# A change to a kernel

A Trainium2 kernel in raw Bass. Each change is traced through the code before it is run; then its result is given, and at the end why.

## The inputs

The reference program's inputs, by name, type and shape:

~~~text
x: float32 [6250, 128]
src: int32 [206250]
dst: int32 [206250]
edge_type_9: int32 [206250]
L0_gnn_W: float32 [128, 128]
L0_gnn_b: float32 [128]
L1_gnn_W_msg: float32 [128, 128]
L1_gnn_b_msg: float32 [128]
L1_gnn_edge_embed: float32 [9, 128]
L1_gnn_W_ih: float32 [384, 128]
L1_gnn_W_hh: float32 [384, 128]
L1_gnn_b_ih: float32 [384]
L1_gnn_b_hh: float32 [384]
~~~

## The kernel

This version passes the check below. Parts that the changes do not touch are left out, as marked.

~~~python
import numpy as np
from contextlib import ExitStack, contextmanager
import concourse.bass as bass
from concourse import mybir
F32, F16, BF16, I32 = mybir.dt.float32, mybir.dt.float16, mybir.dt.bfloat16, mybir.dt.int32
ALU = mybir.AluOpType
ACT = mybir.ActivationFunctionType
AX = mybir.AxisListType.X
N, D, E, TYPES = 6250, 128, 206250, 9
LO = 125
BLOCKS = N // LO
EPS = 1e-5
P = slice(0, LO)
CB = 2
CH = CB * LO
CHUNKS = N // CH
WIN = 2
CHWIN = LO
EDGES_MAX = 128
EDGE = 3 * EDGES_MAX
TA, TB = 3, 3
SLOTS = BLOCKS + TB
WCOLS = WIN * SLOTS
BATCH = 25
# ... lines 25 to 29 left out
AHEAD = 3
RAW = 6
FRING = 6
PARTE = E // LO
# ... lines 34 to 37 left out
NOWHERE = 8191
STEPS = [(0, 1), (1, 3), (3, 8), (8, 14), (14, 20), (20, 25)]
MAXSTEP = 6
FIRSTHEADS = 13
MAGIC = 12582912.0
KEY = 1024
HSCALE = 4096.0
PARTS = [(0, 13), (13, 26), (26, 38), (38, BLOCKS)]
TBATCH = 10
XP = 5
XB = BLOCKS // XP
ON_ACT = 3
# ... lines 50 to 53 left out
heads_in weights_in emb_rows_in dst_in x_in0 x_in1 x_in2 x_in3 x_in4 ends_set ends_in
iotas consts consts0 headhots hist totals counted rows_i bias_parts later_in cand_in0 cand_in1 cand_in2 cand_in3 cand_in4 cand_in5 run_i
runs_in0 runs_in1 runs_in2 runs_in3 runs_in4 runs_in5
# ... lines 57 to 63 stand in the diff
Ghist Ghot Gerows Gturned0 Gturned1 Gsum_in0 Gsum_in1 Gadded0 Gadded1 Gindex Grows0 Grows1 Gsums
Gdiag Gacross Gsame Gproduct
Gaggr GpsX Gx1 Gpvar Gpstd Gpnm Gh1 GpsT Ghst GpsM Gtbs Gx1_kept Gh1T
Gmsg GpsRZ GpsN Grz Gnin Gnn Ghnew GpsO Gresult Gout Gv_chain
""".split()
class Chain:
    def __init__(self, eng, sem):
        self.eng, self.sem, self.base, self.k = eng, sem, 0, 0
    def did(self, ins):
        ins.then_inc(self.sem, 1)
        self.k += 1
        return ins
    def wait(self, but=0):
        self.eng.wait_ge(self.sem, self.base + self.k - but)
# ... lines 78 to 81 left out
        before = self.base + self.k
# ... lines 83 to 94 left out
def positive(eng, sem, value):
    if not isinstance(value, int) or value > 0:
        eng.wait_ge(sem, value)
def spread(a, shape):
    return a.unsqueeze(2).broadcast_to(shape)
def gnn(nc, x, edges, dst, dst_heads, w0t, b0, wmt, bm, emb, wiht, whht, bih, bhh, out):
    ctx = ExitStack()
    sems = {name: ctx.enter_context(nc.semaphore(name)) for name in SEMAPHORES}
    def sem(name):
        return sems[name]
    def sb(name, shape, dt):
        return ctx.enter_context(nc.sbuf_tensor(name, shape, dt))
    def dram(name, shape, dt):
        return nc.dram_tensor(name, shape, dt).ap()
    with ctx:
# ... lines 110 to 114 left out
        x_sb = sb("x_sb", [128, BLOCKS, D], F32)
        ring = sb("ring", [128, 2, SLOTS * CH], F16)
# ... lines 117 to 119 left out
        tabs = [sb(f"tab{k}", [128, TW], F16) for k in range(2)]
# ... lines 121 to 123 left out
        hot = work[:, :].bitcast(F16).rearrange("p (s k n) -> p s k n", s=HOTS, k=BATCH)
        lohot = hot[:, :, :, 0:128]
        combo = hot[:, :, :, 128:HOT]
        typehot = hot[:, :, :, LO - BLOCKS:HOT].rearrange("p s k (m h) -> p s k m h", h=SLOTS)[:, :, :, :, BLOCKS:SLOTS]
        raw = sb("raw", [128, RAW, EDGE], I32)
        raw_edge = raw[:, :, :].rearrange("p g (e k) -> p g k e", k=3)
        fields = sb("fields", [128, FRING, 4, EDGES_MAX], F16)
        F_TA, F_SMALL, F_LO, F_COL = range(4)
        temps = sb("temps", [128, AHEAD * EDGES_MAX], F32)
        temps_h = sb("temps_h", [128, 3, AHEAD * EDGES_MAX], F16)
        mch = sb("mch", [128, 2, 2, CHWIN, 2], F16)
        mch_s = sb("mch_s", [128, 2, 1 + WIN, CHWIN, TB], F16)
        iota_w = sb("iota_w", [128, WCOLS], F16)
        iota_lo = sb("iota_lo", [128, 128], F16)
        iota_row = sb("iota_row", [128, LO + 1], F16)
        iota_t = sb("iota_t", [128, 1 + WIN, TB], F16)
        ident = sb("ident", [128, 128], F32)
        identh = sb("identh", [128, 128], F16)
        nidenth = sb("nidenth", [128, 128], F16)
        ones = sb("ones", [128, 128], F32)
        onesh = sb("onesh", [128, 1], F16)
        iota_s = sb("iota_s", [128, CHUNKS + 1], F16)
# ... lines 146 to 174 left out
        epst = sb("epst", [128, 1], F32)
        w0_sb = sb("w0_sb", [128, D], F32)
        b0_sb = sb("b0_sb", [128, D], F32)
        wm_sb = sb("wm_sb", [128, D], F32)
        bm_sb = sb("bm_sb", [128, D], F32)
        wih_sb = sb("wih_sb", [128, 3 * D], F32)
        whh_sb = sb("whh_sb", [128, 3 * D], F32)
        bg_i = sb("bg_i", [128, 3], F32)
        bg_h = sb("bg_h", [128, 3], F32)
        bg = sb("bg", [128, 2], F32)
        gsc = sb("gsc", [128, D], F32)
        ginv = sb("ginv", [128, 1], F32)
        embs = sb("embs", [TYPES, D], F32)
        embh = sb("embh", [TYPES, 2, D], F16)
        xst = sb("xst", [128, XB, 6], F32)
        xmv = sb("xmv", [128, XB, 2], F32)
        pst = sb("pst", [128, CB, 6], F32)
# ... lines 192 to 197 stand in the diff
        junks = sb("junk", [128, 2 * JUNK, D], F16)
        junk, junk_sq = junks[:, 0:JUNK, :], junks[:, JUNK:2 * JUNK, :]
# ... lines 200 to 203 left out
        early = tabs[0][:, :].bitcast(F32)
        def carve(words, at, *shape):
            n = int(np.prod(shape))
            a = words[:, at:at + n]
            if len(shape) > 1:
                a = a.rearrange("p (a b) -> p a b", a=shape[0])
            return a, at + n
        below = early[:, 0:(MAXSTEP * CAND + 1) // 2].bitcast(F16)[:, 0:MAXSTEP * CAND]\
            .rearrange("p (g n) -> p g n", g=MAXSTEP)
        at = (MAXSTEP * CAND + 1) // 2
        emb_sb, at = carve(early, at, TYPES, D)
        sq, at = carve(early, at, D)
        gtmp, at = carve(early, at, D)
        embf, at = carve(early, at, D)
        embf = embf[0:TYPES, :]
        bias_high, at = carve(early, at, D)
# ... lines 220 to 233 stand in the diff
        psD = [ps[:, 4 + k, 0:CH] for k in range(2)]
        psX = ps[P, 6, 0:CB * D].rearrange("p (b f) -> p b f", f=D)
# ... lines 236 to 244 stand in the diff
        psTurn = ps[:, 7, 0:4 * CHWIN].rearrange("p (k w) -> p k w", k=4)
        psFlag = ps[0:1, 7, 508:509]
# ... lines 247 to 249 left out
        flat_e = ring32[:, 0:3 * PARTE]
        flat_i = flat_e.rearrange("p (n a) -> p n a", a=3).rearrange("p n a -> p a n")
        flat_f = ring32[:, 3 * PARTE:7 * PARTE].bitcast(F32).rearrange("p (a n) -> p a n", a=4)
# ... lines 253 to 256 left out
        rows_in, erows_in, diag, same, lower, sums, before = (cut(k, 128) for k in range(7))
# ... lines 258 to 264 left out
        Gx1s, at = carve(work, 2048, CB, D)
        Gh1s, at = carve(work, at, CB, D)
        Gtbs, at = carve(work, at, CB, D)
        Grz, at = carve(work, at, 2, CH)
        Gaggr, at = carve(work, at, CH)
        Ghst, at = carve(work, at, CH)
        Gmsgs, at = carve(work, at, CH)
        Gnin, at = carve(work, at, CH)
        Gnn, at = carve(work, at, CH)
        Ghnew, at = carve(work, at, CH)
        Gpm2, at = carve(work, at, CB)
        Gzero, at = carve(work, at, 128)
# ... lines 277 to 283 left out
        GpsRZ = ps[:, 2, :].rearrange("p (a n) -> p a n", a=2)[:, :, 0:CH]
        GpsN = ps[:, 3, :].rearrange("p (a n) -> p a n", a=2)[:, :, 0:CH]
        NE = LO
        sum_v = [sum_d[L][0:N, :].rearrange("(p b) f -> p b f", p=LO) for L in range(2)]
        def blocks(q):
            return slice(CB * q, CB * q + CB)
# ... lines 290 to 293 left out
        def chunk(m):
            return (CHUNKS - 2, CHUNKS - 1)[m] if m < 2 else m - 2
# ... lines 296 to 299 left out
        def load_x(eng, k):
            for rows in (slice(0, 112), slice(112, LO)):
                eng.dma_start(x_sb[rows, k * XB:(k + 1) * XB, :], x_v[rows, k * XB:(k + 1) * XB, :])\
                   .then_inc(sem(f"x_in{k}"), 16)
# ... lines 304 to 311 stand in the diff
            load_x(sp, 2)
            sp.wait_ge(sem("ends_set"), 1)
            sp.wait_ge(sem("run_i"), 1)
            sp.dma_start(run0[0:LO - 1, CHUNKS:CHUNKS + 1], run0[1:LO, 0:1], allow_slow_non_contiguous=True)\
# ... lines 316 to 319 left out
            for to, a in ((w0_sb, w0t), (wih_sb, wiht), (whh_sb, whht)):
                sp.dma_start(to[:, :], a).then_inc(sem("later_in"), 16)
            sp.wait_ge(sem("scaled"), 1)
            for k in range(TA):
                sp.dma_start(tabv[1][LO + k:LO + k + 1, 0:TB, :, :], embh[TB * k:TB * (k + 1), :, :])\
                  .then_inc(sem("emb_in"), 16)
        def sync_build(sp):
            for c in range(CHUNKS):
# ... lines 328 to 332 left out
                if c < CHUNKS - 2:
                    first = TB * CH
# ... lines 335 to 338 left out
                else:
                    sp.dma_start(ring[LO:128, par, 0:TB * CH], ring[LO:128, par, BLOCKS * CH:SLOTS * CH])\
                      .then_inc(sem("types_moved"), 16)
            for k in range(CHUNKS - 2, CHUNKS):
                sp.wait_ge(sem("hst"), k + 1)
# ... lines 344 to 350 stand in the diff
            q = chunk(m)
            sp.dma_start(out_v[:, blocks(q), :], x_sb[P, blocks(q), :]).then_inc(sem("out"), 16)
# ... lines 353 to 358 stand in the diff
            sp.wait_ge(sem("adj_out0"), 48 * 12)
            sp.wait_ge(sem("adj_out1"), 48 * 11)
            for m in range(2, CHUNKS):
                q, s = chunk(m), slot(m)
                for j, (a, b) in enumerate(PARTS):
                    sp.wait_ge(sem("used1"), 4 * (m - 2) + j + 1)
                    sp.wait_ge(sem("added"), 4 * (m - 2) + j + 1)
# ... lines 366 to 373 left out
        def gpsimd_main(gp):
# ... lines 375 to 379 left out
            gp.memset(ident[:, :], 0.0).then_inc(sem("consts0"), 1)
            gp.iota(thr[:, :], [[WIN, CHUNKS]], base=0, channel_multiplier=BLOCKS, allow_small_or_imprecise_dtypes=True)
            gp.iota(thr1[:, :], [[WIN, CHUNKS]], base=1, channel_multiplier=BLOCKS, allow_small_or_imprecise_dtypes=True)
            gp.memset(run0[:, CHUNKS:CHUNKS + 1], float(E)).then_inc(sem("ends_set"), 1)
# ... lines 384 to 407 left out
            def run_edges(g):
                gp.wait_ge(sem("run_i"), step_of(g) + 1)
                positive(gp, sem("fields"), g - RAW + 1)
# ... lines 411 to 422 left out
        def search_heads(v, ch):
# ... lines 424 to 437 left out
            for a, b in ((0, FIRSTHEADS), (FIRSTHEADS, HPART)):
                shape = [LO, b - a, (LO + 1) // 2, 2]
# ... lines 440 to 444 left out
            v.tensor_copy(totals[P, :], psCnt[:, CHUNKS:CHUNKS + 1].broadcast_to([LO, CHUNKS])).then_inc(sem("totals"), 1)
# ... lines 446 to 451 left out
        def search_runs(v, ch, m):
# ... lines 453 to 462 left out
            v.tensor_scalar(run_i[P, at], run0[P, at], 3.0, None, ALU.mult).then_inc(sem("run_i"), 1)
        def search_odd(v, ch, m):
            a, b = STEPS[m]
            at, n = slice(a, b), b - a
            ch.did(v.tensor_tensor(below[P, 0:n, :], cand[P, at, :], spread(thr1[P, at], [LO, n, CAND]), ALU.is_lt))
            ch.wait()
            ch.did(v.tensor_reduce(cnt1[P, at], below[P, 0:n, :], AX, ALU.add))
            ch.wait()
        def unpack_steps(v, ch, g, n):
            at, to = slice(g % RAW, g % RAW + n), slice(g % FRING, g % FRING + n)
            t_d = temps[P, 0:n * EDGES_MAX].rearrange("p (g e) -> p g e", g=n)
            t_c, t_n, t_t = (temps_h[P, k, 0:n * EDGES_MAX].rearrange("p (g e) -> p g e", g=n) for k in range(3))
            e_src, e_dst, e_typ = (raw_edge[P, at, k, :] for k in range(3))
            f_lo, f_col, f_ta, f_small = (fields[P, to, k, :] for k in (F_LO, F_COL, F_TA, F_SMALL))
            for k in range(n):
                v.wait_ge(sem(f"runs_in{(g + k) % RAW}"), 16 * ((g + k) // RAW + 1))
            positive(v, sem("turned"), g + n - FRING)
            ch.did(v.tensor_scalar(f_lo, e_src, 1.0 / BLOCKS, KEY + 0.5 / BLOCKS - 0.5, ALU.mult, ALU.add))
            ch.did(v.tensor_scalar(f_ta, e_typ, 1.0 / TB, KEY - 1.0 / TB, ALU.mult, ALU.add))
            ch.did(v.tensor_tensor(t_d, e_dst, spread(thr_key[P, g:g + n], [LO, n, EDGES_MAX]), ALU.subtract))
            done = ch.k
            yield
            ch.wait_to(done)
            ch.did(v.tensor_scalar(t_c, t_d, KEY - 1.0, float(KEY + WIN), ALU.max, ALU.min))
            done = ch.k
            yield
            ch.wait_to(done)
            ch.did(v.tensor_tensor(t_n, t_c, f_lo, ALU.subtract))
            ch.did(v.tensor_tensor(t_t, t_c, f_ta, ALU.subtract))
            ch.did(v.tensor_scalar(over[P, g:g + n].unsqueeze(2), t_c[:, :, EDGES_MAX - 1:EDGES_MAX], float(KEY + WIN),
                                   None, ALU.is_lt))
            done = ch.k
            yield
            ch.wait_to(done)
            ch.did(v.scalar_tensor_tensor(f_col, t_n, float(BLOCKS), e_src, ALU.mult, ALU.add))
            v.scalar_tensor_tensor(f_small, t_t, float(TB), e_typ, ALU.mult, ALU.add).then_inc(sem("fields"), n)
            yield
        def unpack(v, ch, g, n):
            for _ in unpack_steps(v, ch, g, n):
                pass
        def vector_prepare(v, ch):
            v.memset(epst[:, :], EPS)
            search_heads(v, ch)
            v.wait_ge(sem("weights_in"), 96)
            v.tensor_tensor(sq[:, :], wm_sb[:, :], wm_sb[:, :], ALU.mult).then_inc(sem("squares"), 1)
# ... lines 508 to 513 left out
        def split_bias(v, ch):
            ch.did(v.tensor_copy(b_parts[0:1, 0, :], b0_sb[0:1, :]))
            ch.did(v.tensor_copy(bias_high.bitcast(BF16)[:, 0:D], b0_sb[:, :]))
# ... lines 517 to 536 left out
        def row_stats(v, ch, k):
# ... lines 538 to 545 left out
            v.tensor_scalar(nmean[P, at], xmv[P, :, 0], -1.0, None, ALU.mult).then_inc(sem("stats0"), 1)
            v.tensor_scalar(xvar[P, at], xmv[P, :, 1], float(D), None, ALU.mult).then_inc(sem("stats0"), 1)
        def scale_weights(v, ch):
# ... lines 549 to 565 left out
            v.tensor_tensor(embh[:, 1, :], embf[:, :], embh[:, 0, :], ALU.subtract).then_inc(sem("scaled"), 1)
# ... lines 567 to 571 left out
        def scale_rows(v, ch):
# ... lines 573 to 585 left out
            v.tensor_tensor(a0[P, :], a0[P, :], degm[P, :], ALU.mult).then_inc(sem("a_square"), 1)
# ... lines 587 to 593 left out
            v.tensor_tensor(c0[P, :], nmean[P, :], a0[P, :], ALU.mult).then_inc(sem("scale0"), 1)
# ... lines 595 to 601 left out
        def split_rows(v, ch, t):
# ... lines 603 to 609 left out
            v.scalar_tensor_tensor(tabv[0][P, at, 1, :], h0[P, at, :], 0.0, tabv[0][P, at, 0, :], ALU.max,
                                   ALU.subtract).then_inc(sem("tab0"), 1)
        def onehots(v, ch, c, b):
# ... lines 613 to 628 left out
            for d in range(WIN):
                cols = slice(SLOTS * d, SLOTS * d + BLOCKS)
                ch.did(v.tensor_tensor(
# ... lines 632 to 634 left out
                    col2.unsqueeze(2).broadcast_to([128, BATCH, BLOCKS // 2, 2]), ALU.is_equal))
            ch.wait(but=WIN)
            v.tensor_tensor(typehot[:, s, :, :, :],
                            iota_t[:, :, :].unsqueeze(1).broadcast_to([128, BATCH, 1 + WIN, TB]),
                            mch_s[:, par, :, at, :].rearrange("p m k t -> p k m t"),
                            ALU.is_equal).then_inc(sem("onehot"), 1)
        def post0_x_vector(v, ch, k):
            v.wait_ge(sem("psX"), k + 1)
            v.tensor_tensor(x_sb[P, blocks(k), :], psX, x_sb[P, blocks(k), :], ALU.add).then_inc(sem("x1"), 1)
            v.wait_ge(sem("x1"), k + 1)
            for j in range(CB):
                ch.did(v.bn_stats(pst[P, j, :], x_sb[P, CB * k + j, :]))
            ch.wait()
            for j in range(CB):
                last = v.bn_aggr(pmv[P, j, :], pst[P, j, :])
# ... lines 650 to 658 stand in the diff
                    g = c + AHEAD + 1
                    steps = unpack_steps(v, ch, g, min(AHEAD, CHUNKS - g)) if g < CHUNKS else iter(())
                for b in range(BATCHES):
                    onehots(v, ch, c, b)
                    if c >= 2 and (BATCHES * (c - 2) + b) % AHEAD == 0:
# ... lines 664 to 692 left out
                if c == 1:
                    rows_vector(v, ch, 4)
                    split_rows(v, ch, 4)
                    unpack(v, ch, AHEAD, AHEAD)
            post0_x_vector(v, ch, CHUNKS - 2)
            post0_norm_vector(v, ch, CHUNKS - 2)
        def add_counts(v, m, j):
            a, b = (CH * k for k in PARTS[j])
            part, into = ring[P, slot(m), a:b], counted_n[P, a:b]
            if m >= 2:
                v.wait_ge(sem(f"load{slot(m)}_{j}"), 16 * (m // 2))
                v.wait_ge(sem("added"), 4 * (m - 1) + j + 1)
                v.tensor_tensor(into, into, part, ALU.add).then_inc(sem("added"), 1)
            elif m == 1:
                v.wait_ge(sem("added"), j + 1)
# ... lines 708 to 732 stand in the diff
            ch.wait()
        def compare_degrees(v, ch):
            ch.did(v.tensor_reduce(outdeg[P, :], counted_v[P, :, 0:32], AX, ALU.add))
            ch.did(v.tensor_reduce(flags[P, 0:1], over[P, :], AX, ALU.max))
            ch.did(v.tensor_scalar(flags[P, 3:4], flags[P, 3:4], float(CAND), None, ALU.is_ge))
# ... lines 738 to 743 left out
        def vector_layer1(v, ch):
# ... lines 745 to 747 left out
            post0_x_vector(v, ch, last)
            post0_norm_vector(v, ch, last)
# ... lines 750 to 755 stand in the diff
                parts = [divmod(i, 4) for i in range(counted, to)]
                counted = to
# ... lines 758 to 766 left out
            v.wait_ge(sem("added"), 4 * CHUNKS)
# ... lines 768 to 779 left out
        def turn_scalar_steps(act, g):
            par = g % 2
            act.wait_ge(sem("turned"), g + 1)
# ... lines 783 to 796 left out
        def evacuate(act, c, u):
# ... lines 798 to 801 left out
            to = lambda k, banks, m: adj[c % 2][:, :, k:k + banks * m].rearrange("p h (b x) -> p h b x", b=banks)
# ... lines 803 to 806 left out
            else:
                for b in range(2):
                    x = WIN * (BANKW if b == 0 else n - BANKW)
                    last = act.activation(to(WIN * (UNIT * u + BANKW * b), 1, x),
                                          ps[:, s + b:s + b + 1, 0:x * SLOTS].rearrange("p b (x h) -> p h b x", h=SLOTS),
                                          ACT.Copy)
                last.then_inc(sem("evac"), 1)
        def square(act, b):
            positive(act, sem("var0"), b - JUNK + 1)
            act.activation(junk_sq[P, b % JUNK, :], x_sb[P, b, :], ACT.Square, bias=nmean[P, b:b + 1],
                           accum_out=xvar[P, b:b + 1]).then_inc(sem("var0"), 1)
        def scaled_row(act, b):
            last = act.activation(h0[P, b, :], x_sb[P, b, :], ACT.Relu, bias=c0[P, b:b + 1], scale=a0[P, b:b + 1])
            if b % TBATCH == TBATCH - 1:
                last.then_inc(sem("h0"), 1)
        def post0_aggr_scalar(act, k):
            act.wait_ge(sem("used0"), k + 1)
            positive(act, sem("psX"), k)
            act.activation(by_block(aggr[:, :]), by_node(psD[k % 2]), ACT.Relu, scale=1.0 / HSCALE)\
# ... lines 826 to 832 stand in the diff
                post0_h1_half(act, k, j)
        def post0_h1_waits(act, k):
# ... lines 835 to 842 stand in the diff
            act.wait_ge(sem("psT"), k + 1)
            positive(act, sem("psM"), k)
            positive(act, sem("h1T_out"), 16 * k)
            act.activation(hst[:, :], psT, ACT.Copy).then_inc(sem("hst"), 1)
        def post0_high_scalar(act, k):
# ... lines 848 to 850 left out
            act.activation(tabv[1][P, blocks(k), 0, :], psM, ACT.Copy).then_inc(sem("tab_hi"), 1)
        def post0_low_scalar(act, k):
            act.wait_ge(sem("psF"), k + 1)
            act.activation(tabv[1][P, blocks(k), 1, :], psM, ACT.Copy).then_inc(sem("tab_lo"), 1)
# ... lines 855 to 861 left out
        def row_sums(act, k):
# ... lines 863 to 869 left out
            act.activation(nmean[P, at], xsum[P, at], ACT.Copy, scale=-1.0 / D).then_inc(sem("mean0"), 1)
# ... lines 871 to 874 left out
        def scalar_main(act):
# ... lines 876 to 880 left out
            act.activation(gsc[:, :], psB, ACT.Sqrt).then_inc(sem("wm_norm"), 1)
# ... lines 882 to 886 left out
            for c in range(CHUNKS):
                if c == 1:
                    act.wait_ge(sem("a_square"), 1)
                    act.activation(a0[P, :], a0[P, :], ACT.Sqrt).then_inc(sem("a_root"), 1)
# ... lines 891 to 933 left out
        def post1_message_scalar(act, m):
            act.wait_ge(sem("used1"), 4 * m + 4)
# ... lines 936 to 952 stand in the diff
            pe.wait_ge(sem("consts"), 1)
            for j in range(HPART):
                if j in (0, FIRSTHEADS):
                    pe.wait_ge(sem("headhots"), 1 if j == 0 else 2)
                last = pe.matmul(psCnt, headhot[P, j, 0:LO], below_head[P, j, :], start=j == 0, stop=False,
                                 skip_group_check=True)
            last.then_inc(sem("hist"), 1)
            pe.wait_ge(sem("totals"), 1)
            pe.matmul(psCnt[:, 0:CHUNKS], tri[P, P], totals[P, :], start=False, stop=True, skip_group_check=True)\
# ... lines 962 to 965 left out
        def turn_tensor(pe, g):
            pe.wait_ge(sem("fields"), g + 1)
# ... lines 968 to 970 left out
            last.then_inc(sem("turned"), 1)
# ... lines 972 to 992 left out
        def post0_x_tensor(pe, k):
# ... lines 994 to 998 left out
            for j in range(CB):
                pe.matmul(psX[:, j, :], aggr[:, LO * j:LO * (j + 1)], w0_sb[:, :], start=j == 0, stop=False,
                          skip_group_check=True)
# ... lines 1002 to 1008 left out
        def post0_table_tensor(pe, k):
            pe.wait_ge(sem("hst"), k + 1)
            for j in range(CB):
                last = pe.matmul(psM[:, j, :], hst[:, LO * j:LO * (j + 1)], wm_sb[:, :], start=j == 0, stop=False,
                                 skip_group_check=True)
            last.then_inc(sem("psM"), 1)
        def post0_low_tensor(pe, k):
            pe.wait_ge(sem("tab_hi"), k + 1)
            pe.matmul(psM, nidenth[P, P], tabv[1][P, blocks(k), 0, :], start=False, stop=True,
                      skip_group_check=True).then_inc(sem("psF"), 1)
        POST0 = {14: post0_x_tensor, 89: post0_turn_tensor, 104: post0_table_tensor}
        SENT = [0, 14, 38, 60, 80, 100]
        def tensor_build(pe):
            for c in range(CHUNKS):
                sent = 0
                for w in range(CHWIN):
# ... lines 1025 to 1038 left out
                    if c >= 2 and w >= 12:
# ... lines 1040 to 1043 left out
                        to = (SENT[1] * (k - 11) // (BATCH - 12) if b == 0 else
# ... lines 1045 to 1058 left out
            for a, b, post in zip((0, 16, 50, 60, 70), (16, 50, 60, 70, 100), steps + (None,)):
                product0(pe, CHUNKS - 1, a, b)
                if post:
# ... lines 1062 to 1085 stand in the diff
            pe.wait_ge(sem("types_moved"), 32)
            pe.wait_ge(sem("tab_lo"), CHUNKS - 1)
            for m in range(CHUNKS):
                bank = (CHUNKS + m) % 2
                if m:
                    positive(pe, sem("msg"), m - 1)
                else:
                    pe.wait_ge(sem("aggr"), CHUNKS - 1)
                for j, (a, b) in enumerate(PARTS):
                    if m >= 2:
                        pe.wait_ge(sem(f"load{slot(m)}_{j}"), 16 * (m // 2))
                    for h in range(a, b):
                        K = 128 if h < TB else LO
# ... lines 1099 to 1103 left out
                        if h == b - 1:
                            last.then_inc(sem("used1"), 1)
                        if m == 0 and h in LAST0:
# ... lines 1107 to 1118 stand in the diff
            sp.wait_ge(sem("Gtab_zero"), 1)
            zero = tabs[0][:, :].bitcast(F32)[P, 0:(N + LO) // LO * D // 3]
            for k in range(2):
# ... lines 1122 to 1128 left out
            def sums_in(L, n):
                positive(sp, sem(f"Gturned{L}"), n)
                sp.dma_start(sum_in[P, :, :], sum_v[L][:, blocks(n), :]).then_inc(sem(f"Gsum_in{L}"), 16)
            sp.wait_ge(sem("Gadded0"), 16 * PARTE)
            for n in range(CHUNKS):
                sums_in(0, n)
                sp.wait_ge(sem("Gtbs"), n + 1)
                sp.dma_start(table_v[:, blocks(n), :], Gtbs[P, :, :]).then_inc(sem("Gtable1_out"), 16)
            sp.wait_ge(sem("Gadded1"), 16 * PARTE)
            for n in range(CHUNKS):
                sums_in(1, n)
                sp.wait_ge(sem("Gresult"), n + 1)
                sp.dma_start(out_v[:, blocks(n), :], x_sb[P, blocks(n), :]).then_inc(sem("Gout"), 16)
            sp.wait_ge(sem("Gout"), 16 * CHUNKS)
        def general_scalar(act):
            act.wait_ge(sem("Gdeg"), 1)
            act.activation(a0[P, :], deg[P, :], ACT.Sqrt)
            act.activation(outdeg[P, :], xvar[P, :], ACT.Sqrt, bias=epst[P, :], scale=1.0 / D).then_inc(sem("Gdeg_root"), 1)
# ... lines 1147 to 1151 left out
            for n in range(CHUNKS):
                act.wait_ge(sem("Gturned0"), n + 1)
                positive(act, sem("GpsX"), n)
                act.activation(Gaggr, GpsD[n % 2], ACT.Relu).then_inc(sem("Gaggr"), 1)
                act.wait_ge(sem("Gpvar"), n + 1)
                act.activation(prs[P, :], pmv[P, :, 1], ACT.Sqrt, bias=epst[P, :]).then_inc(sem("Gpstd"), 1)
                act.wait_ge(sem("Gpnm"), n + 1)
                positive(act, sem("GpsT"), n)
                for j in range(CB):
                    last = act.activation(Gh1s[P, j, :], Gx1s[P, j, :], ACT.Relu, bias=pnm[P, j:j + 1],
                                          scale=prs[P, j:j + 1])
# ... lines 1163 to 1167 left out
            for n in range(CHUNKS):
                act.wait_ge(sem("Gturned1"), n + 1)
                positive(act, sem("GpsN"), n)
                act.activation(Gmsgs, GpsD[n % 2], ACT.Copy, scale=ginv[:, 0:1]).then_inc(sem("Gmsg"), 1)
                act.wait_ge(sem("GpsRZ"), n + 1)
# ... lines 1173 to 1177 left out
                act.activation(Gnn, Gnin, ACT.Tanh, bias=bg_i[:, 2:3]).then_inc(sem("Gnn"), 1)
        def general_gpsimd(gp):
# ... lines 1180 to 1189 left out
            for L in range(2):
# ... lines 1191 to 1194 left out
                def tile(t):
                    gp.wait_ge(sem("Gindex"), t + 1 + PARTE * L)
# ... lines 1197 to 1202 left out
                    gp.wait_ge(sem("Gsums"), t + 1 + PARTE * L)
# ... lines 1204 to 1207 left out
                if L == 0:
                    for n in range(CHUNKS):
                        gp.wait_ge(sem("Gx1"), n + 1)
                        gp.tensor_copy(x_sb[P, blocks(n), :], Gx1s[P, :, :]).then_inc(sem("Gx1_kept"), 1)
                        gp.wait_ge(sem("Ghst"), n + 1)
                        gp.tensor_copy(gh1T[:, CH * n:CH * (n + 1)], Ghst).then_inc(sem("Gh1T"), 1)
        def general_vector(v):
# ... lines 1215 to 1233 left out
            v.wait_ge(sem("Ghist"), PARTE + 2)
# ... lines 1235 to 1241 left out
            v.tensor_tensor(c0[P, :], nmean[P, :], outdeg[P, :], ALU.mult).then_inc(sem("Gdeg"), 1)
# ... lines 1243 to 1248 left out
            for L in range(2):
                def tile(t):
# ... lines 1251 to 1256 left out
                    v.wait_ge(sem("Gacross"), t + 1 + PARTE * L)
                    v.tensor_scalar(same[P, 0:NE], GpsA[P, 0:NE], dst_f[P, at], None, ALU.is_equal)\
                     .then_inc(sem("Gsame"), 1)
                    v.wait_ge(sem("Gsame"), t + 1 + PARTE * L)
# ... lines 1261 to 1268 left out
                    v.wait_ge(sem("Gproduct"), t + 1 + PARTE * L)
# ... lines 1270 to 1277 left out
        def general_post0_vector(v, ch, n):
# ... lines 1279 to 1281 left out
            v.tensor_tensor(Gx1s[P, :, :], GpsX, x_sb[P, blocks(n), :], ALU.add).then_inc(sem("Gx1"), 1)
# ... lines 1283 to 1297 left out
            v.scalar_tensor_tensor(pnm[P, :], pmv[P, :, 0], -0.5, prs[P, :], ALU.mult, ALU.mult).then_inc(sem("Gpnm"), 1)
# ... lines 1299 to 1302 left out
        def general_post1_vector(v, ch, n):
            if n == 0:
                v.wait_ge(sem("Gh1T"), CHUNKS)
            v.wait_ge(sem("GpsN"), n + 1)
# ... lines 1307 to 1309 left out
            v.tensor_tensor(Gnin, Gnin, GpsN[:, 0, :], ALU.add).then_inc(sem("Gnin"), 1)
# ... lines 1311 to 1318 left out
            v.tensor_tensor(x_sb[P, blocks(n), :], GpsM, x_sb[P, blocks(n), :], ALU.add).then_inc(sem("Gresult"), 1)
        def general_tensor(pe):
            pe.wait_ge(sem("Gtab_zero"), 1)
            zero = Gzero.bitcast(F16)
            pe.matmul(GpsHist, zero[P, 0:LO], zero[P, 0:BLOCKS], start=True, stop=False,
                      skip_group_check=True).then_inc(sem("Ghist"), 1)
            with pe.Fori(0, PARTE) as t:
                pe.wait_ge(sem("Ghot"), t + 1)
                pe.matmul(GpsHist, ghot[P, 0:LO], ghot[P, 128:128 + BLOCKS], start=False, stop=False,
                          skip_group_check=True).then_inc(sem("Ghist"), 1)
            pe.matmul(GpsHist, zero[P, 0:LO], zero[P, 0:BLOCKS], start=False, stop=True,
                      skip_group_check=True).then_inc(sem("Ghist"), 1)
            for L in range(2):
                def tile(t):
                    pe.wait_ge(sem("Gdiag"), t + 1 + PARTE * L)
                    pe.matmul(GpsA[0:NE, 0:NE], ones[0:NE, 0:NE], diag[0:NE, 0:NE], start=True, stop=True)\
                      .then_inc(sem("Gacross"), 1)
                    pe.wait_ge(sem("Gsame"), t + 1 + PARTE * L)
# ... lines 1337 to 1354 left out
        def general_post0_tensor(pe, n):
# ... lines 1356 to 1362 left out
            for j in range(CB):
                last = pe.transpose(GpsT[:, LO * j:LO * (j + 1)], Gh1s[P, j, :], ident[P, P])
# ... lines 1365 to 1370 left out
        def general_post1_tensor(pe, n):
            pe.wait_ge(sem("Gmsg"), n + 1)
            positive(pe, sem("Grz"), n)
            positive(pe, sem("Gnin"), n)
# ... lines 1375 to 1385 stand in the diff
            for j in range(CB):
                last = pe.transpose(GpsM[:, j, :], Ghnew[:, LO * j:LO * (j + 1)], ident[:, :])
# ... lines 1388 to 1412 left out
            ch = Chain(v, sem("v_chain"))
# ... lines 1414 to 1423 left out
def kernel(x, src, dst, edge_type_9, L0_gnn_W, L0_gnn_b, L1_gnn_W_msg, L1_gnn_b_msg, L1_gnn_edge_embed,
           L1_gnn_W_ih, L1_gnn_W_hh, L1_gnn_b_ih, L1_gnn_b_hh):
# ... lines 1426 to 1439 stand in the diff
            for n, a in arrays.items()]
    out = nc.dram_tensor("out", (N, D), F32, kind="ExternalOutput").ap()
# ... lines 1442 to 1444 left out
~~~

## The check

Each version is built for the chip and then run in the instruction-level simulator with its race detector on. The run must end, and the outputs must be finite and agree with the reference within bounds. A version can fail by a data race, a semaphore race, a deadlock, NaN or inf, wrong values, a read of memory that it has not written, or a refusal by the build. The simulator fills memory that was never written with NaN and refuses most reads of bytes that still belong to an earlier tile. The race detector takes semaphore waits and drains, with what follows from them, as order. Queue order serves between TensorE's matmuls and transposes, except in the row-tile case below; on another engine it does not order a compute instruction's write after an earlier compute instruction's read, whatever the distance. It also counts as data races, when nothing orders them, two engines on one PSUM bank and 32-partition quadrant, reads included; two matmuls from different row tiles of one tiling mode into one bank and quadrant; and two Pool instructions in which different Q7 cores both read or both write the same 16 partitions, the cores being counted from each operand's start partition. A wait on an engine's compute instruction covers its earlier compute instructions. Most reads of SBUF or PSUM bytes last written under another tensor's name are refused, padding included.

## Change 1, to the kernel above

~~~diff
--- before.py
+++ after.py
@@ -57,7 +57,7 @@
 squares sq_sum wm_norm stats0 scaled g_col emb_in sums0 mean0 var0 a_square a_root scale0 h0 tab0
 fields turned mch onehot built spent evac adj_out0 adj_out1 types_moved
 used0 aggr psX x1 pvar pstd pnm h1 psT hst psM tab_hi psF tab_lo h1T_out
-used1 added h1c_in0 h1c_in1 msg psRZ psN rz nin nn hnew psO result out
+used1 added h1c_in0 h1c_in1 msg psN rzin rz nin nn hnew h1n result out bias_rows
 load0_0 load0_1 load0_2 load0_3 load1_0 load1_1 load1_2 load1_3
 mismatch flag_sum flag_set v_chain
 Gflat_in Gx_in Gxb Gh0 Gdeg Gdeg_root Gconst Gtab_zero Gsum_zero Gemb_out Gh0_scaled Gtable_out Gtable1_out
@@ -192,6 +192,8 @@
         pmv = sb("pmv", [128, CB, 2], F32)
         prs = sb("prs", [128, CB], F32)
         pnm = sb("pnm", [128, CB], F32)
+        prs_n = sb("prs_n", [128, BLOCKS], F32)
+        pnm_n = sb("pnm_n", [128, BLOCKS], F32)
         h1s = sb("h1s", [128, CB, D], F32)
         aggr = sb("aggr", [128, CH], F32)
         hst = sb("hst", [128, CH], F32)
@@ -220,14 +222,20 @@
         bias_rest, at = carve(early, at, D)
         raw_dst, at = carve(early.bitcast(I32), 0, PARTE + 1)
         unsorted = early[:, at:at + PARTE // 2].bitcast(F16)
+        at += PARTE // 2
+        bias_i, at = carve(early, at, 3 * D)
+        bias_h, at = carve(early, at, 3 * D)
+        over_halves = lambda a: a.unsqueeze(1).broadcast_to([LO, CB, a.shape[-1]])
         h0 = tabs[1][:, :].bitcast(F32).rearrange("p (b f) -> p b f", f=D)
         words = raw[:, :, :].rearrange("p g n -> p (g n)").bitcast(F32)
-        rz, at = carve(words, 0, 2, CH)
+        h1c, at = carve(words, 0, 2, CH)
         msgs, at = carve(words, at, CH)
-        nin, at = carve(words, at, CH)
-        nn, at = carve(words, at, CH)
-        hnew, at = carve(words, at, CH)
-        h1c, at = carve(words, at, 2, CH)
+        by_half = lambda a: a.rearrange("p (j n) -> p j n", j=CB)
+        rz, at = carve(words, at, CB * 2 * D)
+        h1n, at = carve(words, at, 2, CB * D)
+        nin, at = carve(words, at, CB * D)
+        nn, at = carve(words, at, CB * D)
+        rz, h1n, nin, nn = by_half(rz[P, :]), [by_half(h1n[P, k, :]) for k in range(2)], by_half(nin[P, :]), by_half(nn[P, :])
         counted_n = work[:, 0:BLOCKS * CH // 2].bitcast(F16)
         counted_v = counted_n.rearrange("p (h n) -> p h n", n=CH)
         ps = ctx.enter_context(nc.psum_tensor("ps", [128, 8, 512], F32))
@@ -236,9 +244,8 @@
         psT = ps[:, 6, 0:CH]
         psM2 = ps[P, 6, 256:256 + CB * D]
         psM = psM2.rearrange("p (b f) -> p b f", f=D)
-        psRZ = ps[:, 0, :].rearrange("p (a n) -> p a n", a=2)[:, :, 0:CH]
-        psN = ps[:, 1, :].rearrange("p (a n) -> p a n", a=2)[:, :, 0:CH]
-        psO = ps[P, 2, 0:CB * D].rearrange("p (b f) -> p b f", f=D)
+        psGates = ps[P, 0:2, :]
+        psNI, psRZ, psNH = psGates[:, :, 0:D], psGates[:, :, D:3 * D], psGates[:, :, 3 * D:4 * D]
         psB = ps[:, 6, 0:128]
         psG = ps[:, 5, 0:1]
         psCnt = ps[P, 4, 0:CHUNKS + 1]
@@ -304,8 +311,9 @@
         def sync_prepare(sp):
             sp.dma_start(heads_i[:, :], dst_heads).then_inc(sem("heads_in"), 16)
             for to, a in ((wm_sb[:, :], wmt), (bm_sb[:, :], bm.partition_broadcast(128)), (embs[:, :], emb),
-                          (b0_sb[:, :], b0.partition_broadcast(128)), (bg_i[:, :], bih), (bg_h[:, :], bhh)):
-                sp.dma_start(to, a).then_inc(sem("weights_in"), 16)
+                          (b0_sb[:, :], b0.partition_broadcast(128)), (bg_i[:, :], bih.rearrange("(a f) -> f a", a=3)),
+                          (bg_h[:, :], bhh.rearrange("(a f) -> f a", a=3))):
+                sp.dma_start(to, a, allow_slow_non_contiguous=True).then_inc(sem("weights_in"), 16)
             sp.wait_ge(sem("cand_in0"), 16)
             sp.dma_start(emb_sb.rearrange("p t f -> p (t f)"), emb.rearrange("t f -> (t f)").partition_broadcast(128))\
               .then_inc(sem("emb_rows_in"), 16)
@@ -344,7 +352,7 @@
                 sp.dma_start(h1T_d[k], hst[:, :]).then_inc(sem("h1T_out"), 16)
         def sync_h1(sp, m):
             sp.wait_ge(sem("h1T_out"), 16 * CHUNKS)
-            positive(sp, sem("hnew"), m - 1)
+            positive(sp, sem("psN"), m - 1)
             sp.dma_start(h1c[:, m % 2, :], h1T_d[chunk(m)]).then_inc(sem(f"h1c_in{m % 2}"), 16)
         def sync_result(sp, m):
             sp.wait_ge(sem("result"), m + 1)
@@ -353,6 +361,8 @@
         def sync_layer1(sp):
             sp.wait_ge(sem("used0"), CHUNKS)
             halo = bass.AP(tensor=dst.tensor, offset=dst.offset, ap=[[PARTE, LO], [1, PARTE + 1]])
+            for to, a in ((bias_i, bih), (bias_h, bhh)):
+                sp.dma_start(to[P, :], a.partition_broadcast(LO)).then_inc(sem("bias_rows"), 16)
             sp.dma_start(raw_dst[P, :], halo).then_inc(sem("dst_in"), 16)
             sync_h1(sp, 0)
             sync_h1(sp, 1)
@@ -650,9 +660,10 @@
             last.then_inc(sem("pvar"), 1)
         def post0_norm_vector(v, ch, k):
             v.wait_ge(sem("pstd"), k + 1)
-            ch.did(v.reciprocal(prs[P, :], prs[P, :]))
-            ch.wait()
-            v.scalar_tensor_tensor(pnm[P, :], pmv[P, :, 0], -1.0, prs[P, :], ALU.mult, ALU.mult).then_inc(sem("pnm"), 1)
+            ch.did(v.reciprocal(prs_n[P, blocks(k)], prs_n[P, blocks(k)]))
+            ch.wait()
+            v.scalar_tensor_tensor(pnm_n[P, blocks(k)], pmv[P, :, 0], -1.0, prs_n[P, blocks(k)], ALU.mult, ALU.mult)\
+             .then_inc(sem("pnm"), 1)
         def vector_build(v, ch):
             for c in range(CHUNKS):
                 if c >= 2 and c % AHEAD == 2:
@@ -708,25 +719,33 @@
                 v.tensor_tensor(into, into, part, ALU.add).then_inc(sem("added"), 1)
             else:
                 v.tensor_copy(into, part).then_inc(sem("added"), 1)
+        def bias_vector(v, ch):
+            v.wait_ge(sem("bias_rows"), 32)
+            ch.did(v.tensor_tensor(bias_i[P, 0:2 * D], bias_i[P, 0:2 * D], bias_h[P, 0:2 * D], ALU.add))
         def post1_gate_vector(v, ch, m):
             v.wait_ge(sem("psN"), m + 1)
+            ch.wait()
+            v.tensor_tensor(rz, psRZ, over_halves(bias_i[P, 0:2 * D]), ALU.add).then_inc(sem("rzin"), 1)
+            positive(v, sem("nn"), m)
+            ch.did(v.tensor_tensor(nin, psNH, over_halves(bias_h[P, 2 * D:3 * D]), ALU.add))
+            ch.did(v.tensor_tensor(nn, psNI, over_halves(bias_i[P, 2 * D:3 * D]), ALU.add))
+            ch.wait()
             v.wait_ge(sem("rz"), m + 1)
-            positive(v, sem("nn"), m)
-            ch.did(v.scalar_tensor_tensor(nin, psN[:, 1, :], bg_h[:, 2:3], rz[:, 0, :], ALU.add, ALU.mult))
-            ch.wait()
-            v.tensor_tensor(nin, nin, psN[:, 0, :], ALU.add).then_inc(sem("nin"), 1)
+            ch.did(v.tensor_tensor(nin, nin, rz[:, :, 0:D], ALU.mult))
+            ch.wait()
+            v.tensor_tensor(nin, nin, nn, ALU.add).then_inc(sem("nin"), 1)
         def post1_state_vector(v, ch, m):
             v.wait_ge(sem("nn"), m + 1)
-            positive(v, sem("psO"), m)
-            ch.did(v.tensor_tensor(hnew, h1c[:, m % 2, :], nn, ALU.subtract))
-            ch.wait()
-            ch.did(v.tensor_tensor(hnew, rz[:, 1, :], hnew, ALU.mult))
-            ch.wait()
-            v.tensor_tensor(hnew, nn, hnew, ALU.add).then_inc(sem("hnew"), 1)
+            v.wait_ge(sem("h1n"), m + 1)
+            ch.did(v.tensor_tensor(nin, h1n[m % 2], nn, ALU.subtract))
+            ch.wait()
+            ch.did(v.tensor_tensor(nin, rz[:, :, D:2 * D], nin, ALU.mult))
+            ch.wait()
+            v.tensor_tensor(nin, nn, nin, ALU.add).then_inc(sem("hnew"), 1)
         def post1_out_vector(v, m):
             q = chunk(m)
-            v.wait_ge(sem("psO"), m + 1)
-            v.tensor_tensor(x_sb[P, blocks(q), :], psO, x_sb[P, blocks(q), :], ALU.add).then_inc(sem("result"), 1)
+            v.wait_ge(sem("hnew"), m + 1)
+            v.tensor_tensor(x_sb[P, blocks(q), :], nin, x_sb[P, blocks(q), :], ALU.add).then_inc(sem("result"), 1)
         def fold_counts(v, ch, to, other):
             ch.did(v.tensor_tensor(counted_v[P, :, 0:to], counted_v[P, :, 0:to], counted_v[P, :, other:other + to],
                                    ALU.add))
@@ -750,6 +769,7 @@
             for j in range(1, 4):
                 add_counts(v, 0, j)
             check_sorted(v, ch)
+            bias_vector(v, ch)
             counted = 4
             for m in range(1, last):
                 to = 4 * (m + 1) + max(0, m + 5 - last)
@@ -826,7 +846,7 @@
                .then_inc(sem("aggr"), 1)
         def post0_std_scalar(act, k):
             act.wait_ge(sem("pvar"), k + 1)
-            act.activation(prs[P, :], pmv[P, :, 1], ACT.Sqrt, bias=epst[P, :]).then_inc(sem("pstd"), 1)
+            act.activation(prs_n[P, blocks(k)], pmv[P, :, 1], ACT.Sqrt, bias=epst[P, :]).then_inc(sem("pstd"), 1)
         def post0_h1_scalar(act, k):
             post0_h1_waits(act, k)
             for j in range(CB):
@@ -835,8 +855,8 @@
             act.wait_ge(sem("pnm"), k + 1)
             positive(act, sem("psT"), k)
         def post0_h1_half(act, k, j):
-            ins = act.activation(h1s[P, j, :], x_sb[P, CB * k + j, :], ACT.Relu, bias=pnm[P, j:j + 1],
-                                 scale=prs[P, j:j + 1])
+            b = CB * k + j
+            ins = act.activation(h1s[P, j, :], x_sb[P, b, :], ACT.Relu, bias=pnm_n[P, b:b + 1], scale=prs_n[P, b:b + 1])
             if j == CB - 1:
                 ins.then_inc(sem("h1"), 1)
         def post0_hst_scalar(act, k):
@@ -936,17 +956,22 @@
             positive(act, sem("psN"), m)
             act.activation(by_block(msgs), by_node(psD[(CHUNKS + m) % 2]), ACT.Copy, scale=ginv[:, 0:1])\
                .then_inc(sem("msg"), 1)
+        def post1_h1_scalar(act, m):
+            positive(act, sem("hnew"), m - 1)
+            for j in range(CB):
+                b = CB * chunk(m) + j
+                last = act.activation(h1n[m % 2][:, j, :], x_sb[P, b, :], ACT.Relu, bias=pnm_n[P, b:b + 1],
+                                      scale=prs_n[P, b:b + 1])
+            last.then_inc(sem("h1n"), 1)
         def post1_gate_scalar(act, m):
-            act.wait_ge(sem("psRZ"), m + 1)
-            positive(act, sem("hnew"), m)
-            for a in range(2):
-                last = act.activation(rz[:, a, :], psRZ[:, a, :], ACT.Sigmoid, bias=bg[:, a:a + 1])
-            last.then_inc(sem("rz"), 1)
+            act.wait_ge(sem("rzin"), m + 1)
+            act.activation(rz, rz, ACT.Sigmoid).then_inc(sem("rz"), 1)
             act.wait_ge(sem("nin"), m + 1)
-            act.activation(nn, nin, ACT.Tanh, bias=bg_i[:, 2:3]).then_inc(sem("nn"), 1)
+            act.activation(nn, nin, ACT.Tanh).then_inc(sem("nn"), 1)
         def scalar_layer1(act):
             post0_scalar(act, CHUNKS - 1)
             for m in range(CHUNKS):
+                post1_h1_scalar(act, m)
                 post1_message_scalar(act, m)
                 post1_gate_scalar(act, m)
         def tensor_prepare(pe):
@@ -1062,24 +1087,14 @@
                     post(pe, CHUNKS - 2)
         def post1_gates_tensor(pe, m):
             pe.wait_ge(sem("msg"), m + 1)
-            positive(pe, sem("rz"), m)
             positive(pe, sem("nin"), m)
             pe.wait_ge(sem(f"h1c_in{m % 2}"), 16 * (m // 2 + 1))
-            h = h1c[:, m % 2, :]
-            for a in range(2):
-                w = slice(D * a, D * (a + 1))
-                pe.matmul(psRZ[:, a, :], wih_sb[:, w], msgs, start=True, stop=False)
-                last = pe.matmul(psRZ[:, a, :], whh_sb[:, w], h, start=False, stop=True)
-            last.then_inc(sem("psRZ"), 1)
-            w = slice(2 * D, 3 * D)
-            pe.matmul(psN[:, 0, :], wih_sb[:, w], msgs, start=True, stop=True)
-            pe.matmul(psN[:, 1, :], whh_sb[:, w], h, start=True, stop=True).then_inc(sem("psN"), 1)
-        def post1_turn_tensor(pe, m):
-            pe.wait_ge(sem("hnew"), m + 1)
-            positive(pe, sem("result"), m)
             for j in range(CB):
-                last = pe.transpose(psO[:, j, :], hnew[:, LO * j:LO * (j + 1)], ident[:, :])
-            last.then_inc(sem("psO"), 1)
+                at = slice(LO * j, LO * (j + 1))
+                pe.matmul(psGates[:, j, 0:3 * D], msgs[:, at], wih_sb[:, :], start=True, stop=False, skip_group_check=True)
+                last = pe.matmul(psGates[:, j, D:4 * D], h1c[:, m % 2, at], whh_sb[:, :], start=False, stop=True,
+                                 skip_group_check=True)
+            last.then_inc(sem("psN"), 1)
         LAST0 = {8: post0_x_tensor, 26: post0_turn_tensor, 31: post0_table_tensor, 36: post0_low_tensor}
         def tensor_layer1(pe):
             pe.wait_ge(sem("emb_in"), 16 * TA)
@@ -1107,12 +1122,9 @@
                             LAST0[h](pe, CHUNKS - 1)
                     if m and j == 1:
                         post1_gates_tensor(pe, m - 1)
-                    if m and j == 3:
-                        post1_turn_tensor(pe, m - 1)
             post1_gates_tensor(pe, CHUNKS - 1)
             pe.wait_ge(sem("mismatch"), 1)
             pe.matmul(psFlag, over[P, 0:1], ones[P, 0:1], start=True, stop=True).then_inc(sem("flag_sum"), 1)
-            post1_turn_tensor(pe, CHUNKS - 1)
         def general_sync(sp):
             sp.dma_start(flat_e[P, :], edges[0:E, :].rearrange("(p n) k -> p (n k)", p=LO)).then_inc(sem("Gflat_in"), 16)
             sp.dma_start(x_sb[P, :, :], x_v).then_inc(sem("Gx_in"), 16)
@@ -1375,11 +1387,11 @@
             h = gh1T[:, CH * n:CH * (n + 1)]
             for a in range(2):
                 w = slice(D * a, D * (a + 1))
-                pe.matmul(GpsRZ[:, a, :], wih_sb[:, w], Gmsgs, start=True, stop=False)
+                pe.matmul(GpsRZ[:, a, :], wih_sb[:, D * (a + 1):D * (a + 2)], Gmsgs, start=True, stop=False)
                 last = pe.matmul(GpsRZ[:, a, :], whh_sb[:, w], h, start=False, stop=True)
             last.then_inc(sem("GpsRZ"), 1)
             w = slice(2 * D, 3 * D)
-            pe.matmul(GpsN[:, 0, :], wih_sb[:, w], Gmsgs, start=True, stop=True)
+            pe.matmul(GpsN[:, 0, :], wih_sb[:, 0:D], Gmsgs, start=True, stop=True)
             pe.matmul(GpsN[:, 1, :], whh_sb[:, w], h, start=True, stop=True).then_inc(sem("GpsN"), 1)
             pe.wait_ge(sem("Ghnew"), n + 1)
             positive(pe, sem("Gresult"), n)
@@ -1426,14 +1438,14 @@
     import concourse.bacc as bacc
     from concourse.bass_utils import run_bass_kernel_spmd
     turned = lambda a: np.ascontiguousarray(np.asarray(a).T)
-    by_gate = lambda a: np.ascontiguousarray(np.asarray(a).reshape(3, D).T)
+    new_first = lambda a: np.ascontiguousarray(np.roll(np.asarray(a).reshape(3, D, D), 1, axis=0).reshape(3 * D, D).T)
     padded = lambda a, value: np.concatenate([np.asarray(a), np.full(PAD, value, np.asarray(a).dtype)])
     arrays = {
         "x": np.asarray(x), "edges": np.stack([padded(src, 0), padded(dst, NOWHERE), padded(edge_type_9, 0)], axis=1),
         "dst": padded(dst, NOWHERE), "dst_heads": np.ascontiguousarray(np.asarray(dst)[::HLEN].reshape(LO, HPART)),
         "w0t": turned(L0_gnn_W), "b0": np.asarray(L0_gnn_b), "wmt": turned(L1_gnn_W_msg),
-        "bm": np.asarray(L1_gnn_b_msg), "emb": np.asarray(L1_gnn_edge_embed), "wiht": turned(L1_gnn_W_ih),
-        "whht": turned(L1_gnn_W_hh), "bih": by_gate(L1_gnn_b_ih), "bhh": by_gate(L1_gnn_b_hh),
+        "bm": np.asarray(L1_gnn_b_msg), "emb": np.asarray(L1_gnn_edge_embed), "wiht": new_first(L1_gnn_W_ih),
+        "whht": turned(L1_gnn_W_hh), "bih": np.asarray(L1_gnn_b_ih), "bhh": np.asarray(L1_gnn_b_hh),
     }
     nc = bacc.Bacc("TRN2", target_bir_lowering=False, num_devices=1)
     args = [nc.dram_tensor(n, a.shape, mybir.dt.from_np(a.dtype), kind="ExternalInput").ap()
~~~

### Trace

1. The diff hunk by hunk.
 - SEMAPHORES: psRZ and psO go; rzin, h1n and bias_rows come.
 - prs_n and pnm_n, [128, 50] F32, are added.
 - bias_i and bias_h are carved from early (tabs[0]). The carves of raw are laid out anew, with h1c first, and hnew is dropped.
 - psRZ, psN and psO become psGates in banks 0 and 1.
 - bg_i and bg_h are loaded through a rearranged AP, and sync_h1 now waits on psN.
 - sync_layer1 loads the bias rows.
 - The post0 normalisation keeps its factors in prs_n and pnm_n.
 - bias_vector is new; gate, state and out on VectorE are rewritten around rz, nin, nn and h1n.
 - post1_h1_scalar is new and gate_scalar is shorter.
 - gates_tensor puts nodes on partitions, and the turn is gone with its waits on hnew and result.
 - The general path and the host reorder the input weights.

2. Space in raw. It holds 6*384 = 2304 words. h1c takes 0:500, msgs 500:750, rz 750:1262, h1n 1262:1774, nin 1774:2030 and nn 2030:2286, so it fits. The first h1c load waits for `h1T_out` at 16*25, and ScalarE's first h1n write follows post0 of chunk 24, which waits for `pnm` 25. Both come after VectorE's last unpack, which had waited for the gathers into raw.

3. Space in tabs[0]. The h0 view implies 50*128 = 6400 words per table. raw_dst ends at 1651, unsorted at 2476, bias_i at 2860 and bias_h at 3244. The loads follow `used0` at CHUNKS, when the table has been consumed. bias_vector waits for `bias_rows` 32, which is both DMAs in full.

4. Are the gates right in value? `np.roll(..., 1, axis=0)` gives input weights in the order n, r, z. The first matmul fills columns 0:384 with n, r, z, and the second adds r, z, n into 128:512. Columns 128:384 therefore sum r and z; 0:128 is input n and 384:512 is hidden n. In each bank start=True comes first and clears the bits of the bank, so columns 384:512 are overwritten, as the Trainium skill's PSUM page states. Each output is 512 fp32 or less in one bank. The operands are [128,125] and [128,384]. The general path takes D*(a+1) for r and z and 0:D for n, which matches.

5. Biases. r and z get bih + bhh, hidden n gets bhh before the product with r, and input n gets bih. Each VectorE add that reads psRZ, psNH or psNI has one PSUM input and one SBUF input, which is legal. The strided [128,3] load carries `allow_slow_non_contiguous=True`, and six increments still make 96.

6. Reuse of PSUM banks 0 and 1. For chunk m TensorE waits for `nin` m. That increment sits on the last VectorE instruction of gate m-1, after the reads of psRZ, psNH and psNI, so bank access is ordered. msgs is rewritten after `psN` m, when both matmuls have ended. h1c[m%2] is reloaded after `psN` m-1, which is the end of gates m-2: for m=2 that is psN 1. VectorE no longer reads h1c, so this wait is enough.

7. rz. Gate m begins with `ch.wait()`, and state m-1 read rz under `ch.did`, already waited. ScalarE's sigmoid waits for rzin m+1 and VectorE waits for rz m+1. This closes.

8. h1n. ScalarE writes half m%2 after `hnew` m-1, when state m-2 has read it; for m=24 that is hnew 23. State m waits for `h1n` m+1, which also orders ScalarE's read of x_sb before VectorE's update of those blocks. pnm_n and prs_n keep every chunk, so nothing is overwritten there.

9. nn. Its last reader in state m-1 is `tensor_tensor(nin, nn, nin, ALU.add)`, counted by hnew and not by ch. Is that read finished before gate m writes nn? post1_out_vector(m-1) does `v.wait_ge(sem("hnew"), m + 1)` with its own m, that is hnew m. If out m-1 is issued before gate m, the question closes with that line.

10. nin has taken over the part of hnew. Who reads it last? `v.tensor_tensor(x_sb[P, blocks(q), :], nin, x_sb[P, blocks(q), :], ALU.add).then_inc(sem("result"), 1)`. The next writer is `ch.did(v.tensor_tensor(nin, psNH, ...))` in gate m. Before it VectorE waits for:
 - psN m+1;
 - ch, whose last counted instruction in the printed lines lies in state m-1, before out m-1;
 - nn m, counted by a tanh that came before state m-1.
 None of these is result m.

11. Does psN m+1 bring result m in by another road? TensorE's gates m wait for msg m+1, nin m and h1c_in. msg follows used1 and psN m; nin m was counted in gate m-1, ahead of out m-1. h1c for chunk m waits only for `h1T_out` and psN m-1 in the printed lines. The old turn held `positive(pe, sem("result"), m)`, and that wait has gone with the block. For m=1: out 0 reads nin and counts result 1, and gate 1 overwrites nin with psN 2, nn 1 and an old ch value. For m=12 the same holds with result 12. For m=24 out 23 reads and gate 24 writes, unless the omitted tail adds a wait.

12. Could the count additions between the two close it? add_counts waits for `added` 4*(m-1)+j+1, which is the addition four places back. A usual trip makes four additions, so such a wait reaches one issued before out, not after it. A load semaphore would help only if the sync queue had taken result m, or the count of a later VectorE compute instruction, before issuing that load. The calls around lines 366-373 and 758-766 are left out, so this is not excluded in full, but the loads are paced by used1 and added of m-2 and run ahead. If gate m instead came before out m-1, nin would hold the wrong chunk's data, so that order is no rescue.

13. The pair is a write after an earlier read on VectorE. Queue order does not count for it in the check, and the one instruction between them, the rz add, is not waited for before the write.

14. Remaining places. The psFlag matmul in bank 7 keeps its wait on mismatch. No cycle appears: rzin, rz, nin, nn, hnew and result follow one another, and of these TensorE for m waits directly only for nin of m-1. The output DMA waits for result, as before.

15. Weighing. Layout, values, bank reuse and space hold. The one open access is nin, read by post1_out_vector and rewritten by the next gate with no wait on result. As far as the printed lines show, it recurs from chunk 1 on and does not depend on timing. Only an unseen order or wait could cover it. The forecast is a data race on nin.

Verdict before the run: it fails with a data race (chance of passing: 14 in 100).

### Result

The version failed with a data race.

~~~text
RaceCondition: Single-core race (core 0)
WRITE(raw) without proper synchronization with prior op READ(raw) which is DVE instruction #917, but this WRITE is only synchronized with DVE instructions through #915.
Prior Instruction I-5270 : DVE TensorTensor wait:S[hnew]>=1 out=[dt.float32@x_sb_set+5888:[[6400, 125], [1, 256]]] in=[dt.float32@raw_set+1774:[[2304, 125], [1, 256]], dt.float32@x_sb_set+5888:[[6400, 125], [1, 256]]] op=AluOpType.add  update:S[result]++1
Current Instruction I-5281 : DVE TensorTensor wait:S[nn]>=1 out=[dt.float32@raw_set+1774:[[2304, 125], [1, 256]]] in=[dt.float32@ps_set+384:[[4096, 125], [512, 2], [1, 128]], dt.float32@tab0_set+3116:[[6400, 125], [0, 2], [1, 128]]] op=AluOpType.add  update:S[v_chain]++1
~~~

## Trying a fix

Steps 10 and 11 found this. #917 is the m=0 `post1_out_vector` read of nin at raw word 1774, counted by `result`. I-5281 is the m=1 `psNH` add into nin, synchronized only through #915. The repair tried here supplies `result` m before that write.

~~~diff
--- before.py
+++ after.py
@@ -728,4 +728,5 @@
             v.tensor_tensor(rz, psRZ, over_halves(bias_i[P, 0:2 * D]), ALU.add).then_inc(sem("rzin"), 1)
             positive(v, sem("nn"), m)
+            positive(v, sem("result"), m)
             ch.did(v.tensor_tensor(nin, psNH, over_halves(bias_h[P, 2 * D:3 * D]), ALU.add))
             ch.did(v.tensor_tensor(nn, psNI, over_halves(bias_i[P, 2 * D:3 * D]), ALU.add))
~~~

Before gate m writes nin, VectorE now waits for `result` m, which covers the read in out m-1; gate 0 needs no wait. The message shows out 0 issued before gate 1, so the wait can be met there; a different order in the left-out tail would deadlock. Within nin, nn, rz and h1n the other reuses are counted. A fault in values or elsewhere, hidden by this race, is the main remaining risk. Chance of passing: 86 in 100.

The patched version passed the check.

The run confirms that the `result` wait closes the race on `nin` and that the loop, its unprinted tail included, neither deadlocks nor hides a second fault that the check sees; the patched version was not run on a chip. The patch cures the fault. A wait for `result` m+1 at the end of `post1_out_vector` would serve too. The repair need not name `result`: a drain, or a wait on a later VectorE compute instruction, would also cover the read if it stood before the write.

## Why change 1 failed

The rule that decides the case is the check's own: queue order off TensorE does not order a compute instruction's write after an earlier compute instruction's read.

Before the change `hnew` had its own buffer, read last by TensorE and guarded by `positive(v, sem("psO"), m)`. `nin` was read last by ScalarE and guarded by `nn`.

Whether a chip would be harmed is not settled. The Trainium skill's PSUM page calls VectorE's queue strict FIFO, and its VectorE page measures stale data for reads after writes. That page also says that an instruction that is not held may start early.

The trace in hindsight. Steps 10 and 11 decided it, and both hold for the pair in the message. The recount of the layout in steps 2 and 3 agrees with the addresses in the message.

Step 12 rested on left-out lines for the order of loads and additions. Step 13's "the one instruction between them, the rz add" also assumes that unseen call order, since step 12 allowed additions in between. The failing run settles that, at gate 1, no unseen wait covers out 0 and that out 0 is issued before gate 1. It stopped there, so the recurrence in step 15 was not observed. The patched version passed with the wait in every gate from 1 on, so each `result` m can be met where its gate waits for it.

To carry over. When a chain of results is folded into one scratch buffer and its final reader moves onto the writing engine, check that a wait or a drain covering this reader stands before the next write. The reader's own semaphore serves, and so does that of a later compute instruction on the same engine. Waits that came with the old reader need not cover the new one.
